# A change to a kernel

A Trainium2 kernel in Tile. Each change is traced through the code before it is run; then its result is given, and at the end why.

## The inputs

The reference program's inputs, by name, type and shape:

~~~text
x: float32 [8, 100, 1024]
ctx_2048: float32 [8, 722, 1024]
L0_attn_Wq: float32 [1024, 1024]
L0_attn_Wk: float32 [1024, 1024]
L0_attn_Wv: float32 [1024, 2048]
L0_attn_Wg: float32 [1024, 2048]
L0_attn_Wo: float32 [2048, 1024]
L0_attn_g_norm_weight: float32 [256]
L0_xattn_wq: float32 [1024, 2048]
L0_xattn_wk: float32 [1024, 512]
L0_xattn_wv: float32 [1024, 512]
L0_xattn_wo: float32 [2048, 1024]
L0_xattn_wk_ctx: float32 [1024, 512]
L0_xattn_wv_ctx: float32 [1024, 512]
L0_xattn_q_norm_w: float32 [128]
L0_xattn_k_norm_w: float32 [128]
L0_ffn_w_gate: float32 [4096, 1024]
L0_ffn_w_up: float32 [4096, 1024]
L0_ffn_w_down: float32 [1024, 4096]
~~~

## The kernel

This version passes the check below.

~~~python
import math
import concourse.bass as bass
import concourse.tile as tile
from concourse import bass_isa, mybir
from concourse.masks import make_identity
from concourse._compat import with_exitstack
F32 = mybir.dt.float32
FR = mybir.dt.float32r
AF = mybir.ActivationFunctionType
ALU = mybir.AluOpType
PSUM = bass.MemoryType.PSUM
DRAM = bass.MemoryType.DRAM
RED = bass_isa.ReduceOp
P = 128
B, T, D = 8, 100, 1024
NB = 4
N = NB * T
KT = D // P
QT = KT // 2
SC, SH = 722, 362
SN = [SH, SC - SH]
NC = 7
ORDER = (6, 5, 0, 1, 2, 3, 4)
C5 = SC - 5 * P
R6 = SC + T - 6 * P
T6 = T - R6
N6 = 4 * R6
NH1 = 8
NKV = 4
NHID = 32
UNITS = NHID // 2
NEG = -1.0e30
LN_EXP = "natural_log_exp_and_others"
@with_exitstack
def decoder_layer(ctx, tc, xT, cT, w1, wo1, w2, wo2, wc, w3, wd, gw, qw, kw, trig, dec, mask, out):
    nc = tc.nc
    def sbuf(name, bufs, side=None):
        return tc.tile_pool(name=name, bufs=bufs, side=side, reuse_waits="tile")
    cp = ctx.enter_context(sbuf("const", 1))
    wp = ctx.enter_context(sbuf("wp", 1))
    dr = ctx.enter_context(tc.tile_pool(name="dr", bufs=1, space=DRAM))
    ps = ctx.enter_context(tc.tile_pool(name="ps", bufs=1, space=PSUM))
    banks = {"a": 3, "s": 4, "v": 1}
    def bank(tag):
        return ps.tile([P, 512], F32, tag=tag, name=tag, bufs=banks[tag])
    def f32(ap):
        return ap.bitcast(F32)
    def bt(ap):
        return ap.rearrange("p (b t) -> p b t", b=NB)
    def split(dst, src):
        split2(dst[:, 0], dst[:, 1], src)
    def split2(hi, lo, src):
        nc.scalar.copy(hi, src)
        nc.vector.tensor_tensor(lo, src, f32(hi), ALU.subtract)
    def load_w(src, w=None, parts=1):
        st = wp.tile([P, KT * P], F32, tag="wst", name="wst", bufs=3)
        if w is None:
            w = wp.tile([P, 2, KT * P], FR, tag="w", name="w", bufs=4)
        for i in range(parts):
            c = slice(i * KT * P // parts, (i + 1) * KT * P // parts)
            nc.sync.dma_start(out=st[:, c], in_=src[:, c])
            split(w[:, :, c], st[:, c])
        return w
    def load_ws(i):
        w = wp.tile([P, 2, KT * P], FR, tag="w", name="w", bufs=4)
        nc.sync.dma_start(out=f32(w), in_=f32(wcd[i]))
        return w
    def mm3(acc, lh, ll, rh, rl, start, stop, chain=False):
        nc.tensor.matmul(acc, lh, rh, start=start, stop=False, skip_group_check=chain)
        nc.tensor.matmul(acc, lh, rl, start=False, stop=False, skip_group_check=chain)
        nc.tensor.matmul(acc, ll, rh, start=False, stop=stop, skip_group_check=chain)
    def mmw(acc, w, k, rh, rl, start, stop):
        c = slice(k * P, (k + 1) * P)
        mm3(acc, w[:, 0, c], w[:, 1, c], rh, rl, start, stop)
    turn = [0]
    def acc_tag():
        turn[0] += 1
        return "as"[turn[0] % 2]
    def proj(w, z, n=N, tag="a"):
        acc = bank(tag)[:, :n]
        for k in range(KT):
            t = z[k // QT]
            mmw(acc, w, k, t[:, 0, k % QT, :n], t[:, 1, k % QT, :n], k == 0, k == KT - 1)
        return acc
    def ln_exp():
        tc.keep_in_program_order(nc.scalar.preload_act_table_set(LN_EXP))
    def inv_root(pool, ss, eps, n=N, pin=False):
        r = pool.tile([P, n], F32, tag="r0", name="r0")
        ln = nc.scalar.activation(r, ss, AF.Ln, bias=eps)
        if pin:
            tc.keep_in_program_order(ln)
        nc.scalar.activation(r, r, AF.Exp, scale=-0.5)
        q = pool.tile([P, n], F32, tag="r1", name="r1")
        nc.scalar.activation(q, r, AF.Square)
        nc.vector.scalar_tensor_tensor(q, ss, eps, q, ALU.add, ALU.mult)
        nc.vector.scalar_tensor_tensor(q, q, 3.0, r, ALU.subtract, ALU.mult)
        return q
    def all_red(pool, x, tag, op=RED.add):
        y = pool.tile([P, N], F32, tag=tag, name=tag)
        nc.gpsimd.partition_all_reduce(y, x, P, op)
        return y
    def rope(pool, acc, cosw, sinw, tag="t1", op=ALU.add):
        t1 = pool.tile([P, N], F32, tag=tag, name=tag)
        t2 = pool.tile([P, N], F32, tag="t2", name="t2")
        h = P // 2
        nc.scalar.copy(t2[0:h], acc[h:P])
        nc.scalar.copy(t2[h:P], acc[0:h])
        nc.vector.tensor_tensor(bt(t1), bt(acc), cosw[:, None, :].to_broadcast([P, NB, T]), ALU.mult)
        nc.vector.tensor_tensor(bt(t2), bt(t2), sinw[:, None, :].to_broadcast([P, NB, T]), ALU.mult)
        nc.vector.tensor_tensor(t1, t1, t2, op)
        return t1
    def tokens_first(pool, acc, copied=True):
        vt = acc
        if copied:
            vt = pool.tile([P, N], F32, tag="vt", name="vt", bufs=1)
            nc.scalar.copy(vt, acc)
        tr = bank("s")
        for b in range(NB):
            nc.tensor.transpose(tr[0:T, b * P:(b + 1) * P], vt[:, b * T:(b + 1) * T], ident)
        return tr[0:T]
    o1d = dr.tile([NH1, P, 2, 2, 2, N], FR, name="o1d")
    qd = dr.tile([NKV, 4, P, B, 2, T], FR, name="qd")
    kd = dr.tile([NKV, P, B, 2, T], FR, name="kd")
    vd = dr.tile([NKV, T, B, 2, P], FR, name="vd")
    o2d = dr.tile([B, P, NKV, 4, 2, T], FR, name="o2d")
    zd = dr.tile([2, P, KT, N], F32, name="zd")
    zd2 = dr.tile([2, P, KT, N], F32, name="zd2")
    wcd = dr.tile([2 * NKV, P, 2, KT * P], FR, name="wcd")
    hd = dr.tile([QT - 1, 7, P, 2, QT, N], FR, name="hd")
    h3d = dr.tile([4, P, 2, QT, N], FR, name="h3d")
    bp = ctx.enter_context(sbuf("big", 2 * KT // QT))
    def big(shape):
        return bp.tile(shape, FR, tag="big", name="big")
    ident = cp.tile([P, P], F32, name="ident")
    make_identity(nc, ident)
    onem = cp.tile([P, P], F32, name="onem")
    nc.vector.memset(onem, 1.0 / D)
    onem7 = cp.tile([P, P], F32, name="onem7")
    nc.vector.memset(onem7, 1.0 / (D - P))
    def const(v, name):
        t = cp.tile([P, 1], F32, name=name)
        nc.vector.memset(t, v)
        return t
    eps_ln = const(1e-5, "eps_ln")
    eps_o = const(256e-5, "eps_o")
    eps_k = const(128e-6, "eps_k")
    rks = []
    for i in range(2):
        rk = cp.tile([P, 6], F32, name=f"rk{i}")
        nc.vector.memset(rk, 1.0)
        rks.append(rk)
    msk = cp.tile([P, 2, T], F32, name="msk")
    wts = cp.tile([P, 4], F32, name="wts")
    gws = cp.tile([P, 2], F32, name="gws")
    kws = cp.tile([P, 1], F32, name="kws")
    tq = cp.tile([P, 2, T], F32, name="tq")
    tk = cp.tile([P, 2, T], F32, name="tk")
    def load_constants(p, trg):
        dcy = p.tile([T, NH1, T], F32, name="dcy", bufs=1)
        nc.sync.dma_start(out=dcy, in_=dec)
        nc.sync.dma_start(out=msk, in_=mask)
        nc.sync.dma_start(out=wts[:, 0:2], in_=gw)
        nc.sync.dma_start(out=wts[:, 2:3], in_=qw)
        nc.sync.dma_start(out=wts[:, 3:4], in_=kw)
        nc.vector.tensor_scalar(gws, wts[:, 0:2], -8.0, None, ALU.mult)
        nc.vector.tensor_scalar(kws, wts[:, 3:4], -0.5 * math.sqrt(P), None, ALU.mult)
        nc.vector.tensor_scalar(tq, trg[:, 2:4], wts[:, 2:3], None, ALU.mult)
        nc.vector.tensor_scalar(tk, trg[:, 2:4], wts[:, 3:4], None, ALU.mult)
        for t in (tq, tk):
            sw = p.tile([P, T], F32, tag="vt", name="sw", bufs=1)
            nc.vector.tensor_copy(sw, t[:, 1])
            nc.vector.tensor_copy(t[0:P // 2, 1], sw[P // 2:P])
            nc.vector.tensor_copy(t[P // 2:P, 1], sw[0:P // 2])
        return dcy
    def out_proj(half, w, load_o, res, yp, ybufs, p, make_z, dst, after=None):
        og = load_o(half)
        y = yp.tile([P, KT, N], F32, tag="y", name="y", bufs=ybufs)
        s1 = p.tile([P, N], F32, tag="s1", name="s1", bufs=2)
        first = 4 if half == 0 else 1
        for ms in [range(first)] + [[m] for m in range(first, KT)]:
            if half == 1 and KT - 1 in ms:
                early = norm_early(y, s1, p)
            accs = [bank(("aaasaaaa", "sssaaass")[half][m])[:, :N] for m in ms]
            for c in range(2):
                for m, acc in zip(ms, accs):
                    wt = load_w(w[m, c])
                    for k in range(KT):
                        kt = c * KT + k
                        rh, rl = og(kt)
                        a = acc if len(rh.shape) == 2 else bt(acc)
                        mmw(a, wt, k, rh, rl, kt == 0, kt == 2 * KT - 1)
            for m, acc in zip(ms, accs):
                rs = yp.tile([P, N], F32, tag="rs", name="rs", bufs=2)
                nc.sync.dma_start(out=rs, in_=res[half, :, m])
                if half == 1 and m == KT - 1:
                    nc.vector.tensor_tensor(rs, rs, early[0], ALU.subtract)
                nc.vector.tensor_tensor(y[:, m], acc, rs, ALU.add)
                if half == 0 or m < KT - 1:
                    add_up(s1, y, m)
        z = make_z(half)
        if half == 0:
            scaled(y, norm_root(y, s1, p), lambda m: dst[half, :, m], z)
        else:
            norm_more(y, early, p, KT - 1)
            norm_late(y, early, p, lambda m: dst[half, :, m], z)
        if after is not None:
            after(half, y)
        return z
    def add_up(s1, y, m):
        if m > 0:
            nc.vector.tensor_tensor(s1, y[:, 0] if m == 1 else s1, y[:, m], ALU.add)
    def squares(y, p, ms):
        s2 = None
        for m in ms:
            sq = p.tile([P, y.shape[2]], F32, tag="sq", name="sq", bufs=2)
            nc.scalar.activation(sq, y[:, m], AF.Square)
            if s2 is None:
                s2 = sq
            else:
                s3 = p.tile([P, y.shape[2]], F32, tag="s2", name="s2", bufs=2)
                nc.vector.tensor_tensor(s3, s2, sq, ALU.add)
                s2 = s3
        return s2
    def scaled(y, r, dst, z=None):
        for m in range(KT):
            nc.vector.scalar_tensor_tensor(y[:, m], y[:, m], -0.5, r, ALU.mult, ALU.mult)
            if z is not None:
                split(z[m // QT][:, :, m % QT], y[:, m])
            nc.sync.dma_start(out=dst(m), in_=y[:, m])
    def norm_root(y, s1, p):
        n = y.shape[2]
        mean = bank("s")[:, :n]
        nc.tensor.matmul(mean, onem, s1, start=True, stop=True)
        for m in range(KT):
            nc.vector.tensor_tensor(y[:, m], y[:, m], mean, ALU.subtract)
        var = bank("v")[:, :n]
        nc.tensor.matmul(var, onem, squares(y, p, range(KT)), start=True, stop=True)
        vs = p.tile([P, n], F32, tag="vs", name="vs")
        nc.scalar.copy(vs, var)
        return inv_root(p, vs, eps_ln, n)
    def norm_early(y, s1, p, first=KT - 1):
        n = y.shape[2]
        mean = bank("s")[:, :n]
        nc.tensor.matmul(mean, onem7, s1, start=True, stop=True)
        f = (KT - 1) / first
        for m in range(first):
            nc.vector.scalar_tensor_tensor(y[:, m], mean, -f, y[:, m], ALU.mult, ALU.add)
        var, delta = bank("v")[:, :n], bank("s")[:, :n]
        nc.tensor.matmul(var, onem, squares(y, p, range(first)), start=True, stop=False, skip_group_check=True)
        return mean, var, f, delta, first
    def norm_more(y, early, p, m):
        _, var, _, delta, first = early
        nc.tensor.matmul(delta, onem, y[:, m], start=m == first, stop=m == KT - 1, skip_group_check=True)
        nc.tensor.matmul(var, onem, squares(y, p, [m]), start=False, stop=m == KT - 1, skip_group_check=True)
    def norm_late(y, early, p, dst, z=None):
        _, var, _, delta, _ = early
        n = y.shape[2]
        vs = p.tile([P, n], F32, tag="vs", name="vs")
        nc.scalar.activation(vs, delta, AF.Square)
        nc.vector.tensor_tensor(vs, var, vs, ALU.subtract)
        r = inv_root(p, vs, eps_ln, n)
        for m in range(KT):
            nc.vector.tensor_tensor(y[:, m], y[:, m], delta, ALU.subtract)
        scaled(y, r, dst, z)
    H = QT * P
    def load_raw(src):
        st = wp.tile([P, KT * P], F32, tag="wst", name="wst", bufs=3)
        if isinstance(src, list):
            for i, s in enumerate(src):
                nc.sync.dma_start(out=st[:, i * H:(i + 1) * H].rearrange("p (u c) -> p u c", u=QT), in_=s)
        else:
            nc.sync.dma_start(out=st, in_=src)
        return st
    def w_split(src, w=None):
        if w is None:
            w = wp.tile([P, 2, KT * P], FR, tag="w", name="w", bufs=4)
        split(w, src)
        return w
    def seven(pool, src0, src1, zb, tags, temp=None, got=None, into=None):
        r0, r1 = load_raw(src0), load_raw(src1)
        a11, a12, a21, a22 = r0[:, :H], r0[:, H:], r1[:, :H], r1[:, H:]
        x, y, z = (bank(t)[:, :N] for t in tags)
        def prod(acc, wt, b, start=True, stop=True):
            t, c = wt
            for k in range(QT):
                e = slice(c * H + k * P, c * H + (k + 1) * P)
                mm3(acc, t[:, 0, e], t[:, 1, e], zb[b][:, 0, k], zb[b][:, 1, k],
                    start and k == 0, stop and k == QT - 1, True)
        def first(acc, name):
            with tc.high_priority():
                if into is not None:
                    nc.vector.tensor_tensor(into[name], acc, into[name], ALU.add)
                    return None
                t = temp()
                nc.scalar.copy(t, acc)
            return t
        def rest(t, acc, name):
            with tc.high_priority():
                t = t if into is None else into[name]
                nc.vector.tensor_tensor(t, acc, t, ALU.add)
            if got is not None:
                got(name, t)
        ta = w_split(r0)
        v = pool.tile([P, 2 * H], F32, tag="ws", name="ws", bufs=1)
        nc.vector.tensor_tensor(v[:, :H], a21, a22, ALU.add)
        nc.vector.tensor_tensor(a21, a11, a21, ALU.subtract)
        nc.vector.tensor_tensor(a11, v[:, :H], a11, ALU.subtract)
        nc.vector.tensor_tensor(v[:, H:], a12, a11, ALU.subtract)
        yield
        prod(x, (ta, 0), "b11")
        p1 = first(x, "c11")
        td = pool.tile([P, 2, H], FR, tag="wd", name="wd", bufs=1)
        split(td, a11)
        yield
        prod(z, (ta, 1), "b21")
        rest(p1, z, "c11")
        tb = w_split(r1)
        yield
        prod(x, (td, 0), "t2", start=False)
        u2 = first(x, "c21")
        yield
        prod(y, (tb, 0), "t3")
        p7 = first(y, "c22")
        tv = w_split(v)
        yield
        prod(x, (tv, 0), "t1", start=False)
        rest(p7, x, "c22")
        yield
        prod(y, (tb, 1), "t4", start=False)
        rest(u2, y, "c21")
        yield
        prod(x, (tv, 1), "b22", start=False)
        if into is not None:
            rest(None, x, "c12")
        else:
            got("c12", x)
    def in_turn(units):
        at = sorted((7 * i + 2 * j, i) for i in range(len(units)) for j in range(-1, 7))
        started = {}
        for _, i in at:
            make, then = units[i]
            if i not in started:
                started[i] = make()
            try:
                next(started[i])
            except StopIteration:
                then()
    with sbuf("l1", 2) as p:
        def temp():
            return p.tile([P, N], F32, tag="tp", name="tp", bufs=10)
        zb = {}
        for half in range(2):
            for j in (1, 2):
                zb["b%d%d" % (j, half + 1)] = big([P, 2, QT, N])
            if half == 0:
                w0 = load_w(w1[0, 0], parts=4)
            for k in range(KT):
                xs = temp()
                nc.sync.dma_start(out=xs, in_=xT[half, :, k])
                split(zb["b%d%d" % (k // QT + 1, half + 1)][:, :, k % QT], xs)
            if half == 0:
                wk0 = load_w(w1[0, 1])
                trg = p.tile([P, 4, T], F32, name="trg", bufs=1)
                nc.sync.dma_start(out=trg, in_=trig)
        x = [[zb["b11"], zb["b21"]], [zb["b12"], zb["b22"]]]
        dcy = load_constants(p, trg)
        def mixed(k):
            if k == 0:
                for name in ("t1", "t2", "t3"):
                    zb[name] = p.tile([P, 2, QT, N], FR, tag="zt", name=name, bufs=3)
            r = {}
            for name, half, kk in (("b11", 0, k), ("b12", 1, k), ("b21", 0, QT + k), ("b22", 1, QT + k)):
                r[name] = temp()
                nc.sync.dma_start(out=r[name], in_=xT[half, :, kk])
            r["t3"] = temp()
            for name, dst, a, b in (("t3", "t3", "b22", "b12"), ("t1", "b12", "b12", "b11"),
                                    ("t2", "b22", "b22", "b12"), ("t4", "b21", "b21", "b22")):
                nc.vector.tensor_tensor(r[dst], r[a], r[b], ALU.subtract)
                if name == "t4":
                    r4.append(r[dst])
                else:
                    split(zb[name][:, :, k], r[dst])
        r4 = []
        HB = ((0, 0), (1, 1), (0, 1), (1, 0))
        qk, v, oo, ss = {}, {}, {}, {}
        def of_qk(half, i, acc):
            qk[half, i] = rope(p, acc, trg[:, 2 * i], trg[:, 2 * i + 1], f"qk{i}", ALU.subtract)
        def of_v(half, blk, acc, copied):
            tr = tokens_first(p, acc, copied)
            v[half, blk] = p.tile([T, NB * P], F32, tag=f"v{blk}", name="vv")
            nc.scalar.copy(v[half, blk], tr)
        def core(h):
            for half in range(2):
                q, k = qk[half, 0], qk[half, 1]
                pf = p.tile([T, NB, T], F32, tag="pf", name="pf")
                s = bt(bank("v")[0:T, :N])
                for b in range(NB):
                    e = slice(b * T, (b + 1) * T)
                    nc.tensor.matmul(s[:, b], k[:, e], q[:, e], start=True, stop=True)
                nc.vector.tensor_tensor(pf, s, dcy[:, h, None, :].to_broadcast([T, NB, T]), ALU.mult)
                ot = p.tile([P, 2, N], F32, tag="ot", name="ot")
                sq = p.tile([P, 2, N], F32, tag="sq", name="sq", bufs=1)
                for blk in range(2):
                    vv = v[half, blk]
                    o = bank("s")[:, :N]
                    for b in range(NB):
                        nc.tensor.matmul(bt(o)[:, b], vv[:, b * P:(b + 1) * P], pf[:, b], start=True, stop=True)
                    nc.scalar.activation(ot[:, blk], o, AF.Copy, scale=gws[:, blk:blk + 1])
                    nc.scalar.activation(sq[:, blk], o, AF.Square)
                nc.vector.tensor_tensor(sq[:, 0], sq[:, 0], sq[:, 1], ALU.add)
                oo[half], ss[half] = ot, all_red(p, sq[:, 0], "ss")
            w = wp.tile([P, 2, KT * P], FR, tag="w", name="w", bufs=4)
            st = load_raw(wc[h])
            nc.scalar.copy(w[:, 0], st)
            nc.scalar.activation(w[:, 1], f32(w[:, 0]), AF.Copy, scale=-1.0)
            nc.sync.dma_start(out=f32(wcd[h]), in_=f32(w))
            nc.gpsimd.dma_start(out=f32(wcd[h])[:, 1], in_=st, accum_op=ALU.add)
        def gated(h, g):
            ln_exp()
            rs = [inv_root(p, ss[half], eps_o, pin=True) for half in range(2)]
            for half, r in enumerate(rs):
                t = oo[half]
                nc.vector.tensor_tensor(t, t, r[:, None, :].to_broadcast([P, 2, N]), ALU.mult)
                for blk in range(2):
                    nc.vector.tensor_tensor(t[:, blk], t[:, blk], g[half, blk], ALU.mult)
                of = p.tile([P, 2, N], FR, tag="of", name="of", bufs=1)
                split2(of, t, t)
                nc.sync.dma_start(out=f32(o1d[h, :, half, :, 0]), in_=f32(of))
                nc.sync.dma_start(out=f32(o1d[h, :, half, :, 1]), in_=t)
        def silu(acc, t=None):
            t = temp() if t is None else t
            nc.scalar.activation(t, acc, AF.Silu)
            return t
        for i in range(2):
            for half in range(2):
                of_qk(half, i, proj((w0, wk0)[i], x[half]))
            mixed(i)
        for blk in range(2):
            w = load_w(w1[0, 2 + blk])
            for half in range(2):
                of_v(half, blk, proj(w, x[half]), True)
            mixed(2 + blk)
        core(0)
        wg = [load_w(w1[0, 4 + blk]) for blk in range(2)]
        gated(0, {(half, blk): silu(proj(wg[blk], x[half])) for half in range(2) for blk in range(2)})
        zb["t4"] = big([P, 2, QT, N])
        for k in range(QT):
            split(zb["t4"][:, :, k], r4[k])
        C = ("c11", "c22", "c21", "c12")
        def unit(h, i, then):
            c = {}
            return (lambda: seven(p, w1[h, i], w1[h, i + 1], zb, "ass", temp, c.__setitem__),
                    lambda: then(h, [(hb, c[name]) for hb, name in zip(HB, C)]))
        def after_qk(h, c):
            for (half, i), acc in c:
                of_qk(half, i, acc)
        def after_v(h, c):
            for (half, blk), acc in c:
                of_v(half, blk, acc, (half, blk) == HB[3])
            core(h)
        def after_g(h, c):
            gated(h, {hb: silu(acc, None if hb == HB[3] else acc) for hb, acc in c})
        in_turn([unit(h, i, then) for h in range(1, NH1) for i, then in ((0, after_qk), (2, after_v), (4, after_g))])
    def load_o1(half):
        t = [big([P, 2, 2, 2, N]) for _ in range(4)]
        for h in range(NH1):
            nc.sync.dma_start(out=f32(t[h // 2][:, h % 2]), in_=f32(o1d[h, :, half]))
        return lambda k: (t[k // 4][:, k // 2 % 2, k % 2, 0], t[k // 4][:, k // 2 % 2, k % 2, 1])
    z1pool = sbuf("z1", 4)
    z1p = z1pool.__enter__()
    with sbuf("ln1", 1) as p:
        z1 = [out_proj(half, wo1, load_o1, xT, p, 2, p, lambda _: [z1p.tile([P, 2, QT, N], FR, tag="z", name="z")
                                                                 for _ in range(2)], zd) for half in range(2)]
    kapool = sbuf("ka", 2, "right")
    ka = kapool.__enter__()
    cz = []
    def load_context(b):
        cz.clear()
        for hf in range(2):
            n = SN[hf]
            z = [big([P, 2, QT, SH]) for _ in range(2)]
            for k in range(0, KT, 2):
                cs = wp.tile([P, KT * P], F32, tag="wst", name="cs", bufs=3)
                cs = cs[:, :2 * n].rearrange("p (k n) -> p k n", k=2)
                nc.sync.dma_start(out=cs, in_=cT[b, :, k:k + 2, hf * SH:hf * SH + n])
                split(z[k // QT][:, :, k % QT:k % QT + 2, :n], cs)
            cz.append(z)
    def context_keys(kv):
        kall = ka.tile([P, 2, SC + T], FR, tag="kall", name="kall")
        wk = load_ws(2 * kv)
        sq = ka.tile([P, SC], F32, tag="ksq", name="ksq", bufs=1)
        ss = ka.tile([P, 6 * P], F32, tag="kss", name="kss", bufs=1)
        row = dr.tile([6, P], F32, tag="row", name="row", bufs=2)
        nc.gpsimd.memset(ss[:, SC:], 1.0)
        def step(hf):
            n, at = SN[hf], slice(hf * SH, hf * SH + SN[hf])
            acc = proj(wk, cz[hf], n)
            nc.scalar.activation(sq[:, at], acc, AF.Square)
            nc.gpsimd.partition_all_reduce(ss[:, at], sq[:, at], P, RED.add)
            nc.scalar.activation(kall[:, 0, at], acc, AF.Copy, scale=kws)
            nc.vector.scalar_tensor_tensor(kall[:, 1, at], acc, kws, f32(kall[:, 0, at]), ALU.mult, ALU.subtract)
            if hf:
                nc.sync.dma_start(out=row.rearrange("c p -> (c p)")[None, :], in_=ss[0:1])
        return step, (kall, row)
    def context_values(kv):
        wv = load_ws(2 * kv + 1)
        vt = ka.tile([P, SC], F32, bufs=1, tag="cvt", name="cvt")
        for hf in range(2):
            copy = nc.scalar.copy if hf == 0 else nc.vector.tensor_copy
            copy(vt[:, hf * SH:hf * SH + SN[hf]], proj(wv, cz[hf], SN[hf]))
        return vt
    early = []
    with sbuf("l2", 2) as p:
        for kv in range(NKV):
            for i0, i1 in ((0, 4), (4, 6)) if kv == 0 else ((0, 2), (2, 4), (4, 6)):
                if (kv, i0) == (0, 4):
                    load_context(0)
                ws = [load_w(w2[kv, i]) for i in range(i0, i1)]
                if (kv, i0) in ((1, 2), (2, 2)):
                    step, kept = context_keys(kv - 1)
                    early.append(kept)
                if (kv, i0) in ((1, 2), (2, 0), (2, 2), (3, 0)):
                    step(i0 == 0)
                for half in range(2):
                    bs = slice(half * NB, (half + 1) * NB)
                    for i in range(i0, i1):
                        acc = proj(ws[i - i0], z1[half], tag=acc_tag())
                        if i == 5:
                            tr = tokens_first(p, acc).rearrange("p (b d) -> p b d", b=NB)
                            vs = p.tile([T, NB, 2, P], FR, tag="vs", name="vs", bufs=1)
                            split2(vs[:, :, 0], vs[:, :, 1], tr)
                            nc.sync.dma_start(out=f32(vd[kv, :, bs]), in_=f32(vs))
                            continue
                        sq = p.tile([P, N], F32, tag="sq", name="sq")
                        nc.scalar.activation(sq, acc, AF.Square)
                        ss = all_red(p, sq, "ss")
                        tb = tq if i < 4 else tk
                        t = rope(p, acc, tb[:, 0], tb[:, 1])
                        r = inv_root(p, ss, eps_k)
                        nc.vector.scalar_tensor_tensor(
                            t, t, -0.5 if i < 4 else -0.5 * math.sqrt(P), r, ALU.mult, ALU.mult)
                        d = p.tile([P, NB, 2, T], FR, tag="d", name="d", bufs=3)
                        split2(d[:, :, 0], d[:, :, 1], bt(t))
                        nc.sync.dma_start(out=f32(qd[kv, i, :, bs] if i < 4 else kd[kv, :, bs]), in_=f32(d))
    z1pool.__exit__(None, None, None)
    y2pool = sbuf("y2", 1)
    y2p = y2pool.__enter__()
    with sbuf("cx", 2) as p, sbuf("c1", 1) as p1:
        ph = p1.tile([P, NC, N], FR, name="ph")
        pl = p1.tile([P, NC, N], FR, name="pl")
        valls = [p1.tile([P, NC, 2, P], FR, name=f"vall{i}") for i in range(2)]
        for t in [ph[:, 0], pl[:, 0]] + [v[:, 6] for v in valls]:
            nc.gpsimd.memset(f32(t), 0.0)
        for b in range(B):
            if b > 0:
                load_context(b)
            for kv in range(NKV):
                if early:
                    kall, row = early.pop(0)
                else:
                    step, (kall, row) = context_keys(kv)
                    step(0)
                    step(1)
                nc.sync.dma_start(out=f32(kall[:, :, SC:]), in_=f32(kd[kv, :, b]))
                vall = valls[kv % 2]
                nc.sync.dma_start(out=f32(vall[C5:P, 5]), in_=f32(vd[kv, 0:P - C5, b]))
                nc.sync.dma_start(out=f32(vall[0:R6, 6]), in_=f32(vd[kv, P - C5:T, b]))
                q = p.tile([P, 4, 2, T], FR, tag="q", name="q")
                nc.sync.dma_start(out=f32(q).rearrange("p h l t -> p h (l t)"),
                                  in_=f32(qd[kv, :, :, b]).rearrange("h p l t -> p h (l t)"))
                vt = context_values(kv)
                for c0, c1, rows in ((0, 3, P), (3, 5, P), (5, 6, C5)):
                    tr = bank("s")
                    for c in range(c0, c1):
                        nc.tensor.transpose(tr[0:rows, (c - c0) * P:(c - c0 + 1) * P], vt[:, c * P:c * P + rows], ident)
                    src = tr[0:rows, 0:(c1 - c0) * P].rearrange("p (c d) -> p c d", d=P)
                    split2(vall[0:rows, c0:c1, 0], vall[0:rows, c0:c1, 1], src)
                rr = p.tile([P, 6], F32, tag="rr", name="rr")
                with nc.allow_non_contiguous_dma("a row turned into a column"):
                    nc.sync.dma_start(out=rr, in_=row.rearrange("c p -> p c"))
                r0 = p.tile([P, 6], F32, tag="rr0", name="rr0")
                nc.scalar.activation(r0, rr, AF.Ln, bias=eps_k)
                nc.scalar.activation(r0, r0, AF.Exp, scale=-0.5)
                r1 = p.tile([P, 6], F32, tag="rr1", name="rr1")
                nc.vector.tensor_tensor(r1, r0, r0, ALU.mult)
                nc.vector.scalar_tensor_tensor(r1, rr, eps_k, r1, ALU.add, ALU.mult)
                rk = rks[kv % 2]
                nc.vector.scalar_tensor_tensor(rk[:, 0:5], r1[:, 0:5], 3.0, r0[:, 0:5], ALU.subtract, ALU.mult)
                nc.vector.scalar_tensor_tensor(rk[0:C5, 5:6], r1[0:C5, 5:6], 3.0, r0[0:C5, 5:6], ALU.subtract, ALU.mult)
                s = p1.tile([P, NC, N], F32, tag="s", name="s")
                mx = p.tile([P, N], F32, tag="mx", name="mx")
                def part(ap, c):
                    ap = bt(ap)
                    return ap[0:R6, :, T6:] if c == 6 else ap
                for j, c in enumerate(ORDER):
                    rows, n, t0 = (R6, N6, T6) if c == 6 else (P, N, 0)
                    sp = bank("s")[0:rows, :n]
                    kh, kl = (kall[:, i, c * P:c * P + rows] for i in range(2))
                    mm3(bt(sp), kh, kl, q[:, :, 0, t0:], q[:, :, 1, t0:], True, True)
                    sc = s[0:rows, j, :n]
                    if c >= 5:
                        nc.vector.scalar_tensor_tensor(
                            bt(sc), bt(sp), rk[:, 5:6] if c == 5 else 1.0,
                            msk[0:rows, c - 5, None, t0:].to_broadcast([rows, 4, T - t0]), ALU.mult, ALU.add)
                    else:
                        nc.scalar.activation(sc, sp, AF.Copy, scale=rk[:, c:c + 1])
                        nc.vector.tensor_tensor(mx, s[:, 1] if j == 2 else mx, sc, ALU.max)
                    if j == 2:
                        m6 = part(mx, 6)
                        nc.vector.tensor_tensor(m6, m6, bt(s[0:R6, 0, :N6]), ALU.max)
                mb = all_red(p, mx, "mb", RED.max)
                sm = p.tile([P, N], F32, tag="mx", name="sm")
                for j0, j1 in ((0, 1), (1, 3), (3, 5), (5, 7)):
                    if j0 == 0:
                        e = s[0:R6, 0, :N6]
                        nc.vector.tensor_tensor(bt(e), bt(e), part(mb, 6), ALU.subtract)
                        hl = ph[0:R6, 0, :N6], pl[0:R6, 0, :N6]
                    else:
                        e = s[:, j0:j1]
                        nc.vector.tensor_tensor(e, e, mb[:, None, :].to_broadcast([P, j1 - j0, N]), ALU.subtract)
                        hl = ph[:, j0:j1], pl[:, j0:j1]
                    nc.scalar.activation(e, e, AF.Exp)
                    split2(*hl, e)
                    for j in range(max(j0, 2), j1):
                        nc.vector.tensor_tensor(sm, s[:, 1] if j == 2 else sm, s[:, j], ALU.add)
                    if j0 == 1:
                        s6 = part(sm, 6)
                        nc.vector.tensor_tensor(s6, s6, bt(s[0:R6, 0, :N6]), ALU.add)
                sb = all_red(p, sm, "mb")
                ov = bank("v")[:, :N]
                for j in (1, 0, 2, 3, 4, 5, 6):
                    c = ORDER[j]
                    n = N6 if c == 6 else N
                    o = bt(ov)[:, :, T6:] if c == 6 else bt(ov)
                    mm3(o, vall[:, c, 0], vall[:, c, 1], bt(ph[:, j, :n]), bt(pl[:, j, :n]),
                        j == 1, j == NC - 1)
                r = p.tile([P, N], F32, bufs=1, tag="r0", name="r0")
                nc.scalar.activation(r, sb, AF.Ln)
                nc.scalar.activation(r, r, AF.Exp, scale=-1.0)
                nc.vector.tensor_tensor(sb, sb, r, ALU.mult)
                nc.vector.scalar_tensor_tensor(r, sb, 2.0, r, ALU.subtract, ALU.mult)
                of = p.tile([P, N], F32, bufs=1, tag="ofs", name="ofs")
                nc.vector.scalar_tensor_tensor(of, ov, -1.0, r, ALU.mult, ALU.mult)
                oh = p.tile([P, 4, 2, T], FR, bufs=1, tag="oh", name="oh")
                split2(oh[:, :, 0], oh[:, :, 1], bt(of))
                nc.sync.dma_start(out=f32(o2d[b, :, kv]), in_=f32(oh))
    def load_o2(half):
        t = [big([P, NB, 4, 2, T]) for _ in range(NKV)]
        for g in range(NKV):
            nc.sync.dma_start(
                out=f32(t[g]).rearrange("p b h l t -> p b (h l t)"),
                in_=f32(o2d[half * NB:(half + 1) * NB, :, g]).rearrange("b p h l t -> p b (h l t)"))
        return lambda k: (t[k // 4][:, :, k % 4, 0], t[k // 4][:, :, k % 4, 1])
    kapool.__exit__(None, None, None)
    fp = ctx.enter_context(sbuf("fp", 1, "right"))
    z2p = ctx.enter_context(sbuf("z2", 1, "right"))
    zb = {}
    def z_tile():
        return z2p.tile([P, 2, QT, N], FR, tag="z", name="z", bufs=3)
    def f_tile():
        return fp.tile([P, 2, QT, N], FR, tag="f", name="f")
    b12 = f_tile()
    def make_z2(half):
        return [b12 if half == 1 else z_tile(), z_tile()]
    def after2(half, y):
        if half == 0:
            return
        for name in ("t1", "t2", "t3", "t4"):
            zb[name] = big([P, 2, QT, N])
        def put(name, j, a, b):
            t = y2p.tile([P, N], F32, tag="mix", name="mix", bufs=3)
            nc.vector.tensor_tensor(t, a, b, ALU.subtract)
            split(zb[name][:, :, j], t)
            return t
        for j in range(QT):
            r = []
            for k in (j, QT + j):
                r.append(y2p.tile([P, N], F32, tag="rs", name="rs", bufs=2))
                nc.sync.dma_start(out=r[-1], in_=zd2[0, :, k])
            t2 = put("t2", j, y[:, QT + j], put("t1", j, y[:, j], r[0]))
            put("t3", j, y[:, QT + j], y[:, j])
            put("t4", j, r[1], t2)
    with sbuf("lnp2", 1) as p:
        z2 = [out_proj(half, wo2, load_o2, zd, y2p, 1, p, make_z2, zd2, after2) for half in range(2)]
    zb["b11"], zb["b21"], zb["b22"] = z2[0][0], z2[0][1], z2[1][1]
    sppool = sbuf("sp", 1, "right")
    sp = sppool.__enter__()
    def temp():
        return sp.tile([P, N], F32, tag="s", name="s", bufs=10)
    C = ("c11", "c12", "c21", "c22")
    ws = [[load_w(w3[i, part]) for part in range(2)] for i in range(2)]
    gs = {}
    for half in range(2):
        for i in range(2):
            ag, au = (proj(w, z2[half], tag=acc_tag()) for w in ws[i])
            t = temp()
            nc.scalar.activation(t, ag, AF.Silu)
            nc.vector.tensor_tensor(t, t, au, ALU.mult)
            gs[C[2 * i + half]] = t
    y2pool.__exit__(None, None, None)
    ffpool = sbuf("ff", 1)
    ff = ffpool.__enter__()
    ORDER7 = ("b11", "b21", "b22", "t1", "t3", "t2", "t4")
    gates, hid = {}, {}
    def gated_block(u, name, acc):
        if u not in hid:
            hid[u] = ff.tile([P, 4, N], F32, tag="r", name="r")
        r = hid[u]
        at = r[:, C.index(name)]
        if acc is None:
            nc.vector.tensor_copy(at, gs[name])
        else:
            nc.vector.tensor_tensor(at, acc, gates[u, name], ALU.mult)
        done[u] = done.get(u, 0) + 1
        if done[u] == 4:
            combine(u, r)
    done = {}
    def combine(u, r):
        h = ff.tile([P, 7, N], FR, tag="h", name="h")
        q, j = u // QT, u % QT
        if q == QT - 1:
            split2(h[:, 0:4], r, r)
            nc.sync.dma_start(out=f32(h3d[:, :, 0, j]).rearrange("c p n -> p c n"), in_=f32(h[:, 0:4]))
            nc.sync.dma_start(out=f32(h3d[:, :, 1, j]).rearrange("c p n -> p c n"), in_=r)
            return
        t = ff.tile([P, 4, N], F32, tag="t", name="t")
        pairs = r.rearrange("p (i x) n -> p i x n", x=2)
        nc.vector.tensor_tensor(t[:, 0:2], pairs[:, :, 1], r[:, 0:2], ALU.subtract)
        nc.vector.tensor_tensor(t[:, 2], r[:, 3], t[:, 0], ALU.subtract)
        nc.vector.tensor_tensor(t[:, 3], r[:, 2], t[:, 2], ALU.subtract)
        split2(h[:, 3:7], t, t)
        split2(h[:, 1:3], r[:, 2:4], r[:, 2:4])
        split2(h[:, 0], r[:, 0], r[:, 0])
        to = lambda a, b, l: f32(hd[q, a:b, :, l, j]).rearrange("c p n -> p c n")
        nc.sync.dma_start(out=to(0, 7, 0), in_=f32(h))
        nc.sync.dma_start(out=to(0, 1, 1), in_=r[:, 0:1])
        nc.sync.dma_start(out=to(1, 3, 1), in_=r[:, 2:4])
        nc.sync.dma_start(out=to(3, 7, 1), in_=t)
    def gate_unit(u):
        def got(name, acc):
            t = temp() if name == "c12" else acc
            nc.scalar.activation(t, acc, AF.Silu)
            gates[u, name] = t
        return lambda: seven(fp, w3[2 * u, 0], w3[2 * u + 1, 0], zb, "ass", temp, got), lambda: None
    def up_unit(u):
        return (lambda: seven(fp, w3[2 * u, 1], w3[2 * u + 1, 1], zb, "ass", temp,
                              lambda name, acc: gated_block(u, name, acc)), lambda: after_up(u))
    pools = []
    def after_up(u):
        if u == QT:
            load_chunk(0, down_order[:1])
        elif u == UNITS - 2:
            load_y(fp)
        elif u == UNITS - 1:
            ffpool.__exit__(None, None, None)
            sppool.__exit__(None, None, None)
            load_y(ctx.enter_context(sbuf("yy", 1)))
            pools.append(sbuf("hk", 1))
            hk = pools[0].__enter__()
            hk_slots.append(lambda: hk.tile([P, 2, QT, N], FR, tag="h", name="h", bufs=2))
            slots[0:0] = hk_slots * 2
    slots = [f_tile, z_tile, z_tile] + [lambda: big([P, 2, QT, N])] * 4 + [z_tile]
    down_order = ("b11", "b21", "t2", "t3", "t1", "t4", "b22")
    chunk, hk_slots = {}, []
    y2 = []
    def next_slot():
        slots.append(slots.pop(0))
        return slots[-1]()
    def load_chunk(q, names):
        for name in names:
            chunk[q, name] = next_slot()
            nc.sync.dma_start(out=f32(chunk[q, name]), in_=f32(hd[q, ORDER7.index(name)]))
    def load_y(pool):
        for _ in range(2):
            m = 2 * len(y2)
            y2.append(pool.tile([P, 2, 2 * N], F32, tag="y", name="y", bufs=2))
            for half in range(2):
                nc.sync.dma_start(out=y2[-1][:, :, half * N:(half + 1) * N], in_=zd2[half, :, m:m + 2])
    class rows:
        shape = (P, KT, N)
        def __init__(self, half):
            self.at = slice(half * N, (half + 1) * N)
        def __getitem__(self, key):
            return y2[key[1] // 2][:, key[1] % 2, self.at]
    def down_w(q, m):
        w = wd[q * QT:(q + 1) * QT, m // QT].rearrange("u p c -> p u c")
        c = m % QT * 2 * P
        return [w[:, :, c + i * P:c + (i + 1) * P] for i in range(2)]
    def down_unit(q, m):
        def make():
            if m == 0 and q == 0:
                load_chunk(0, down_order[1:])
            z = {name: chunk[q, name] for name in ORDER7}
            into = {"c%d%d" % (i + 1, j + 1): y2[m // 2][:, i, j * N:(j + 1) * N] for i in range(2) for j in range(2)}
            return seven(fp, down_w(q, m), down_w(q, m + 1), z, "ass", into=into)
        def then():
            if m != 2:
                return
            if q < QT - 2:
                load_chunk(q + 1, down_order)
            else:
                for half in range(2):
                    z3.append([next_slot() for _ in range(2)])
                    for i in range(2):
                        nc.sync.dma_start(out=f32(z3[half][i]), in_=f32(h3d[2 * i + half]))
        return make, then
    for name in C:
        gated_block(0, name, None)
    z3 = []
    in_turn([unit(u) for u in range(1, UNITS) for unit in (gate_unit, up_unit)]
            + [down_unit(q, m) for q in range(QT - 1) for m in range(0, KT, 2)])
    pools[0].__exit__(None, None, None)
    slots = [slot for slot in slots if slot not in hk_slots]
    ln_exp()
    with sbuf("ln3", 2, "right") as lnp:
        ws = []
        for half in range(2):
            y = rows(half)
            s1 = lnp.tile([P, N], F32, tag="s1", name="s1", bufs=2)
            early = None
            for m in range(KT):
                if half == 0:
                    w = None
                    if m >= QT:
                        w = next_slot().rearrange("p l k n -> p l (k n)")[:, :, :KT * P]
                    ws.append(w_split(load_raw(down_w(QT - 1, m)), w))
                elif m == KT - 2:
                    early = norm_early(y, s1, lnp, m)
                acc = proj(ws[m], z3[half], tag=acc_tag())
                if early:
                    nc.vector.scalar_tensor_tensor(y[:, m], early[0], -early[2], y[:, m], ALU.mult, ALU.add)
                nc.vector.tensor_tensor(y[:, m], y[:, m], acc, ALU.add)
                if early:
                    norm_more(y, early, lnp, m)
                else:
                    add_up(s1, y, m)
            dst = lambda m, half=half: out[:, m, half * N:(half + 1) * N]
            if half == 0:
                scaled(y, norm_root(y, s1, lnp), dst)
            else:
                norm_late(y, early, lnp, dst)
def _chunks(w, n):
    import numpy as np
    K, M = w.shape
    a = w.reshape(K // (n * P), n, P, M // P, P)
    return np.ascontiguousarray(a.transpose(3, 0, 2, 1, 4)).reshape(M // P, K // (n * P), P, n * P)
def _constants():
    import numpy as np
    inv = 1.0 / 10000.0 ** (np.arange(0, P, 2, dtype=np.float32) / np.float32(P))
    fr = np.arange(T, dtype=np.float32)[:, None] * inv.astype(np.float32)[None, :]
    cos, sin = np.cos(fr).T, np.sin(fr).T
    c = np.concatenate([cos, cos], 0)
    s = np.concatenate([sin, -sin], 0)
    sc = np.float32(P ** -0.5)
    trig = np.stack([c * sc, s * sc, c, s], 1).astype(np.float32)
    gamma = 1.0 - np.exp2(-5.0 - np.arange(NH1, dtype=np.float64))
    i = np.arange(T)
    diff = i[None, :] - i[:, None]
    d = np.where(diff[None] >= 0, np.exp2(np.log2(gamma)[:, None, None] * np.maximum(diff, 0)[None]), 0.0)
    dec = np.ascontiguousarray(d.transpose(1, 0, 2)).astype(np.float32)
    own = np.where(diff < 0, np.float32(NEG), np.float32(0.0)).astype(np.float32)
    mask = np.zeros((P, 2, T), np.float32)
    mask[C5:, 0] = own[:P - C5]
    mask[:R6, 1] = own[P - C5:]
    return trig, dec, mask
def kernel(**inputs):
    import numpy as np
    import concourse.bacc as bacc
    from concourse.bass_utils import run_bass_kernel_spmd as run
    a = {k: np.asarray(v) for k, v in inputs.items()}
    xT = a["x"].reshape(2, N, KT, P).transpose(0, 3, 2, 1)
    cT = a["ctx_2048"].reshape(B, SC, KT, P).transpose(0, 3, 2, 1)
    q, k, v, g = (_chunks(a["L0_attn_W" + c], KT)[:, 0] for c in "qkvg")
    w1 = np.concatenate([q[:, None], k[:, None], v.reshape(NH1, 2, P, -1), g.reshape(NH1, 2, P, -1)], 1)
    wo1 = _chunks(a["L0_attn_Wo"], KT)
    q, k, v = (_chunks(a["L0_xattn_w" + c], KT)[:, 0] for c in "qkv")
    w2 = np.concatenate([q.reshape(NKV, 4, P, -1), k[:, None], v[:, None]], 1)
    wo2 = _chunks(a["L0_xattn_wo"], KT)
    k, v = (_chunks(a["L0_xattn_w%s_ctx" % c], KT)[:, 0] for c in "kv")
    wc = np.stack([k, v], 1).reshape(2 * NKV, P, -1)
    g, u = (_chunks(a["L0_ffn_w_" + c].T, KT)[:, 0] for c in ("gate", "up"))
    w3 = np.stack([g, u], 1)
    wd = _chunks(a["L0_ffn_w_down"].T, 2).reshape(2, QT, UNITS, P, 2 * P).transpose(2, 0, 3, 1, 4)
    wd = wd.reshape(UNITS, 2, P, KT * P)
    gw = a["L0_attn_g_norm_weight"].reshape(2, P).T
    qw = a["L0_xattn_q_norm_w"].reshape(P, 1)
    kw = a["L0_xattn_k_norm_w"].reshape(P, 1)
    trig, dec, mask = _constants()
    ins = dict(xT=xT, cT=cT, w1=w1, wo1=wo1, w2=w2, wo2=wo2, wc=wc, w3=w3, wd=wd, gw=gw, qw=qw, kw=kw,
               trig=trig, dec=dec, mask=mask)
    nc = bacc.Bacc("TRN2", target_bir_lowering=False, num_devices=1)
    arrays, args = {}, []
    for name, arr in ins.items():
        arr = np.ascontiguousarray(arr)
        arrays["in_" + name] = arr
        args.append(nc.dram_tensor("in_" + name, arr.shape, mybir.dt.from_np(arr.dtype), kind="ExternalInput").ap())
    args.append(nc.dram_tensor("out_y", (P, KT, 2 * N), F32, kind="ExternalOutput").ap())
    with tile.TileContext(nc, schedule_with_timeline_sim=True) as tc:
        decoder_layer(tc, *args)
    r = run(nc, [arrays], core_ids=[0])
    y = np.asarray(r.results[0]["out_y"])
    return np.ascontiguousarray(y.reshape(P, KT, B, T).transpose(2, 3, 1, 0)).reshape(B, T, D)
~~~

## The check

Each version is built for the chip and then run in the instruction-level simulator with its race detector on. The run must end, and the outputs must be finite and agree with the reference within bounds. A version can fail by a data race, a semaphore race, a deadlock, NaN or inf, wrong values, a read of memory that it has not written, or a refusal by the build. The simulator fills memory that was never written with NaN and refuses most reads of bytes that still belong to an earlier tile. Tile gives a tile its slot at its first write; tiles of one tag take their slots in the order in which the code first writes them, while other ready work may be reordered; a deadlock over slots is found when the kernel is built. The race detector takes semaphore waits and drains, with what follows from them, as order. Queue order serves between TensorE's matmuls and transposes, except in the row-tile case below; on another engine it does not order a compute instruction's write after an earlier compute instruction's read, whatever the distance. It also counts as data races, when nothing orders them, two engines on one PSUM bank and 32-partition quadrant, reads included; two matmuls from different row tiles of one tiling mode into one bank and quadrant; and two Pool instructions in which different Q7 cores both read or both write the same 16 partitions, the cores being counted from each operand's start partition. A wait on an engine's compute instruction covers its earlier compute instructions. Most reads of SBUF or PSUM bytes last written under another tensor's name are refused, padding included.

## Change 1, to the kernel above

~~~diff
--- before.py
+++ after.py
@@ -118,7 +118,8 @@
         for b in range(NB):
             nc.tensor.transpose(tr[0:T, b * P:(b + 1) * P], vt[:, b * T:(b + 1) * T], ident)
         return tr[0:T]
-    o1d = dr.tile([NH1, P, 2, 2, 2, N], FR, name="o1d")
+    o1d = dr.tile([QT, P, 2, 2, 2, N], FR, name="o1d")
+    o1m = dr.tile([7, P, QT, N], F32, name="o1m")
     qd = dr.tile([NKV, 4, P, B, 2, T], FR, name="qd")
     kd = dr.tile([NKV, P, B, 2, T], FR, name="kd")
     vd = dr.tile([NKV, T, B, 2, P], FR, name="vd")
@@ -423,10 +424,25 @@
                 nc.vector.tensor_tensor(t, t, r[:, None, :].to_broadcast([P, 2, N]), ALU.mult)
                 for blk in range(2):
                     nc.vector.tensor_tensor(t[:, blk], t[:, blk], g[half, blk], ALU.mult)
+                if h >= QT:
+                    continue
                 of = p.tile([P, 2, N], FR, tag="of", name="of", bufs=1)
                 split2(of, t, t)
                 nc.sync.dma_start(out=f32(o1d[h, :, half, :, 0]), in_=f32(of))
                 nc.sync.dma_start(out=f32(o1d[h, :, half, :, 1]), in_=t)
+            if h < QT:
+                return
+            b1, b2 = oo[0], oo[1]
+            t1, t2, t4, t3 = g[0, 0], g[1, 1], g[0, 1], b2[:, 0]
+            nc.vector.tensor_tensor(t1, b2[:, 0], b1[:, 0], ALU.subtract)
+            nc.vector.tensor_tensor(t3, b2[:, 1], b2[:, 0], ALU.subtract)
+            nc.vector.tensor_tensor(t2, b2[:, 1], t1, ALU.subtract)
+            nc.vector.tensor_tensor(t4, b1[:, 1], t2, ALU.subtract)
+            to = lambda a, n: o1m[a:a + n, :, h - QT].rearrange("c p n -> p c n")
+            nc.sync.dma_start(out=to(0, 2), in_=b1)
+            nc.sync.dma_start(out=to(2, 2), in_=b2)
+            for i, t in enumerate((t1, t2, t4)):
+                nc.sync.dma_start(out=o1m[4 + i, :, h - QT], in_=t)
         def silu(acc, t=None):
             t = temp() if t is None else t
             nc.scalar.activation(t, acc, AF.Silu)
@@ -461,16 +477,78 @@
         def after_g(h, c):
             gated(h, {hb: silu(acc, None if hb == HB[3] else acc) for hb, acc in c})
         in_turn([unit(h, i, then) for h in range(1, NH1) for i, then in ((0, after_qk), (2, after_v), (4, after_g))])
-    def load_o1(half):
-        t = [big([P, 2, 2, 2, N]) for _ in range(4)]
-        for h in range(NH1):
-            nc.sync.dma_start(out=f32(t[h // 2][:, h % 2]), in_=f32(o1d[h, :, half]))
-        return lambda k: (t[k // 4][:, k // 2 % 2, k % 2, 0], t[k // 4][:, k // 2 % 2, k % 2, 1])
     z1pool = sbuf("z1", 4)
     z1p = z1pool.__enter__()
+    def z1_tile():
+        return z1p.tile([P, 2, QT, N], FR, tag="z", name="z")
+    class halfrows:
+        def __init__(self, tiles, half):
+            self.tiles, self.at, self.shape = tiles, slice(half * N, (half + 1) * N), (P, KT, N)
+        def __getitem__(self, key):
+            return self.tiles[key[1] // 2][:, key[1] % 2, self.at]
+    def by_eight(y, w, og, half, s1, p):
+        early = None
+        for m in range(KT):
+            if half == 1 and m == KT - 1:
+                early = norm_early(y, s1, p)
+            wt = load_w(w(m))
+            acc = bank(acc_tag())[:, :N]
+            for k in range(KT):
+                rh, rl = og(k)
+                a = acc if len(rh.shape) == 2 else bt(acc)
+                mmw(a, wt, k, rh, rl, k == 0, k == KT - 1)
+            if early:
+                nc.vector.scalar_tensor_tensor(y[:, m], early[0], -early[2], y[:, m], ALU.mult, ALU.add)
+            nc.vector.tensor_tensor(y[:, m], y[:, m], acc, ALU.add)
+            if half == 1 and not early:
+                add_up(s1, y, m)
+            yield early
     with sbuf("ln1", 1) as p:
-        z1 = [out_proj(half, wo1, load_o1, xT, p, 2, p, lambda _: [z1p.tile([P, 2, QT, N], FR, tag="z", name="z")
-                                                                 for _ in range(2)], zd) for half in range(2)]
+        yt = [p.tile([P, 2, 2 * N], F32, name=f"y{i}") for i in range(QT)]
+        ys = [halfrows(yt, half) for half in range(2)]
+        s1 = [p.tile([P, N], F32, tag="s1", name="s1", bufs=2) for _ in range(2)]
+        def load_o1(half):
+            t = [big([P, 2, 2, 2, N]) for _ in range(2)]
+            for h in range(QT):
+                nc.sync.dma_start(out=f32(t[h // 2][:, h % 2]), in_=f32(o1d[h, :, half]))
+            return lambda k: (t[k // 4][:, k // 2 % 2, k % 2, 0], t[k // 4][:, k // 2 % 2, k % 2, 1])
+        def load_rows(half):
+            for i in range(QT):
+                nc.sync.dma_start(out=yt[i][:, :, half * N:(half + 1) * N], in_=xT[half, :, 2 * i:2 * i + 2])
+        OPS = ("b11", "b21", "t3", "b22", "t1", "t2", "t4")
+        with sbuf("op1", 1) as op:
+            zb = {}
+            tiles = {"b11": lambda: op.tile([P, 2, QT, N], FR, name="ob"), "b22": lambda: big([P, 2, QT, N]),
+                     "t4": lambda: big([P, 2, QT, N])}
+            og = load_o1(0)
+            eight = by_eight(ys[0], lambda m: wo1[m, 0], og, 0, s1[0], p)
+            next(eight)
+            load_rows(0)
+            for name in ("b11", "b21", "t2", "t3", "t1", "t4", "b22"):
+                z = zb[name] = tiles.get(name, z1_tile)()
+                nc.sync.dma_start(out=f32(z[:, 1]), in_=o1m[OPS.index(name)])
+                next(eight)
+                split2(z[:, 0], z[:, 1], f32(z[:, 1]))
+            load_rows(1)
+            og = load_o1(1)
+            def rows_unit(m):
+                def w(mm):
+                    v = wo1[mm, 1].rearrange("p (h b c) -> p b h c", b=2, c=P)
+                    return [v[:, i] for i in range(2)]
+                into = {"c%d%d" % (i + 1, j + 1): yt[m // 2][:, i, j * N:(j + 1) * N]
+                        for i in range(2) for j in range(2)}
+                def then():
+                    for i in (m, m + 1):
+                        add_up(s1[0], ys[0], i)
+                return lambda: seven(op, w(m), w(m + 1), zb, "ass", into=into), then
+            in_turn([rows_unit(m) for m in range(0, KT, 2)])
+        z1 = [[z1_tile() for _ in range(2)]]
+        scaled(ys[0], norm_root(ys[0], s1[0], p), lambda m: zd[0, :, m], z1[0])
+        for early in by_eight(ys[1], lambda m: wo1[m, 0], og, 1, s1[1], p):
+            pass
+        z1.append([z1_tile() for _ in range(2)])
+        norm_more(ys[1], early, p, KT - 1)
+        norm_late(ys[1], early, p, lambda m: zd[1, :, m], z1[1])
     kapool = sbuf("ka", 2, "right")
     ka = kapool.__enter__()
     cz = []
~~~

### Trace

1. Hunks in order.
 - `o1d` shrinks from `NH1` to `QT` heads, and a DRAM tile `o1m` [7, P, QT, N] F32 appears.
 - `gated`: heads 4 to 7 skip the `of` split. They form t1, t2, t3, t4 in the `oo` and gate tiles and send seven operands to `o1m`.
 - `load_o1` and the two `out_proj` calls on `wo1` go. New names are `z1_tile`, `halfrows`, `by_eight`, the `yt` tiles, the pool `op1`, and `rows_unit` over `seven`. Tags touched are `z`, `big`, `s1`, `ob`, `ws`, `wd`, `wst`, `w` and banks a, s, v.

2. `o1d` indices. Writes go to `o1d[h, ...]` after `if h >= QT: continue`, so h is 0 to 3. Reads run `for h in range(QT)` into `t[h // 2][:, h % 2]`, two big tiles. `og(k)` for k = 0..7 takes `t[k // 4]`, so t[0] or t[1]. In bounds, and `wo1[m, 0]` covers the same eight k tiles, heads 0 to 3.

3. Are the mixes in `gated` right? `oo[half]` holds two blocks, so b1 = (b11, b21) and b2 = (b12, b22). t1 = b12 - b11 lands in `g[0, 0]`. t3 = b22 - b12 lands in `b2[:, 0]` after t1 has consumed b12. t2 = b22 - t1 and t4 = b21 - t2 match the formulas in `mixed`. The gates are read in the loop before they are overwritten, and for h ≥ 4 all are SBUF temps: `silu` moves the PSUM one, HB[3] = (1, 0), to a temp, and the others come through `temp()` in `seven`. The operands are legal for VectorE.

4. Does the naming agree on reload? `to(0, 2)` stores b11, b21; `to(2, 2)` stores t3, b22; rows 4, 5, 6 are t1, t2, t4. `OPS` lists b11, b21, t3, b22, t1, t2, t4, so the order agrees. Shapes: `o1m[i]` is [P, QT, N], and `z[:, 1]` is the same. `split2(z[:, 0], z[:, 1], f32(z[:, 1]))` writes hi first, then lo in place over the identical pattern; the first reader of `z[:, 1]` follows the DMA that writes it.

5. Weights. `wo1[mm, 1]` is [P, 1024] with columns (h, b, c). `v[:, i]` is [P, 4, 128], which `load_raw` puts at `st[:, i * H:...]`. So a11 is row block m with block 0, a12 with block 1, and k in zb counts heads 4 to 7. `into` maps c11, c12, c21, c22 to row m + i and half j of `yt[m // 2]`, the same place `halfrows.__getitem__` addresses. This closes.

6. Space, since the total is close. const: 1536 for three [P, P] tiles, 2400 for msk, tq, tk, and 256 for the padded small tiles, 4192. wp: 12288 + 32768 = 45056. big: 4 × 12800 = 51200. z1: 51200. ln1: yt 25600, s1 3200, sq 3200, s2 3200, vs, r0, r1 4800, giving 40000. op1: ob 12800, ws 4096, wd 4096, giving 20992. Sum 212640 bytes. The Trainium skill's page on SBUF leaves about 208 KiB of 224 after the descriptor scratch, about 212,800, so about 200 bytes remain. As a cross-check, the l1 phase sums by the same method to 212832 and builds.

7. Slots. Tag `z` has 4: b21, t2, t3, t1 are first written there, then z1[0] and z1[1] after the products end. Tag `big` has 4: two for `load_o1(0)`, then t4 and b22. `load_o1(1)` needs the first two back. Their readers are all of `eight`: one `next` before the loop and seven inside make m = 0..7, so all eight are traced by then. No slot cycle appears.

8. Now the contents of y at each `next(eight)`. The lines are:
 `og = load_o1(0)`, `eight = by_eight(ys[0], ...)`, `next(eight)`, `load_rows(0)`.
 A generator runs to its first yield. For m = 0, half 0, that body does `load_w(w(0))`, takes a bank, issues the 24 matmuls, skips the `if early` line, and then executes
 `nc.vector.tensor_tensor(y[:, m], y[:, m], acc, ALU.add)`
 before `yield early`. So the question is who writes `ys[0][:, 0]` = `yt[0][:, 0, 0:400]` before this read.

9. Writers of yt[0]: its `p.tile([P, 2, 2 * N], ...)` call writes nothing, and no memset exists. The residual DMA is inside `load_rows(0)`, called on the line after `next(eight)`. `load_rows(1)` and `rows_unit` come later still. In code order, the order from which Tile derives dependencies, the add is the first instruction to touch yt[0], reading it and taking its slot by its own write. The DMA for i = 0 is then a later write to the same bytes and is ordered after the add, not before it. Reordering cannot repair this.

10. What lies there? z1 occupies the 51200 bytes after the common 100448, so `y0` starts near 151648, inside the range that l1's tiles filled up to 212832. The read therefore meets bytes last written under l1 tensors' names, or NaN where none wrote. This is a certain fault on any schedule. Were it tolerated, `load_rows(0)` would then overwrite row 0 with plain `xT`, losing heads 0 to 3's share for output tile 0 of half 0. The values would also be wrong.

11. Other trips: the second `next` is m = 1 and reads `yt[0][:, 1]`, loaded by then; m = 7 reads `yt[3]`, also loaded. Half 1 is clean, because `load_rows(1)` precedes `in_turn` and `by_eight(ys[1], ...)`. Only m = 0 of half 0 is affected.

12. Norm and PSUM. For half 0, `then` adds rows m and m + 1 into `s1[0]` after the unit's last update. For half 1, `norm_early` at m = 7 has first = 7, f = 1, and `onem7` divides by 896, which agrees. mean and delta hold two s banks, var holds v, and `acc` fits the remainder.

13. Weighing: the operand algebra, slots and space close, the latter by about 200 bytes. The certain fault is the read of `yt[0][:, 0]` before `load_rows(0)`, which comes earlier than any value comparison. The forecast is a refused read of unwritten memory or an earlier tile's bytes; wrong values in row 0 would come second.

Verdict before the run: it reads memory that it has not written, or goes out of bounds (chance of passing: 3 in 100).

### Result

The version read memory that it had not written, or went out of bounds.

~~~text
RuntimeError: Attempt to read data for sbuf tensor y0_4316 (id: 528) accessed memory that's potentially conflicting with
  - t2_280 (line 371, id: 53)
~~~

## Trying a fix

Steps 8 to 10 found this fault. The tensor y0_4316 is `yt[0]`, read by the add of m = 0; t2_280, at line 371, is the `zt` tile that `mixed` names t2. The residual DMA must be traced before the first `next(eight)`.

~~~diff
--- before.py
+++ after.py
@@ -523,6 +523,6 @@
             og = load_o1(0)
             eight = by_eight(ys[0], lambda m: wo1[m, 0], og, 0, s1[0], p)
+            load_rows(0)
             next(eight)
-            load_rows(0)
             for name in ("b11", "b21", "t2", "t3", "t1", "t4", "b22"):
                 z = zb[name] = tiles.get(name, z1_tile)()
~~~

With `load_rows(0)` first, four DMAs write half 0 of all four `yt` tiles before any add reads them, and row 0 keeps its share of heads 0 to 3. Half 1 was already in order. No tile is added, so the spare bytes and the slot counts stand. The remaining risk is a fault in the seven products or the norms that the refused read hid; their operand order, row mapping and sums close when traced. Chance of passing: 90 in 100.

The patched version passed the check.

The pass confirms that the first add into `yt[0]` now has its residual, and that the slots and the rest of the change hold in the simulator; the patched version was not run on a chip. The patch cures the fault and keeps the whole change. It gives up only a place in code order: the four row loads now stand ahead of the first `wo1` weight load.

## Why change 1 failed

The deciding rule, that most reads of an earlier tile's bytes are refused, comes from the check: a tile call writes nothing, so an in-place add needs an earlier write to its bytes. Before the change `out_proj` loaded each residual row into `rs` and then wrote `y[:, m]` from `acc` and `rs`, so `y` was never read before it was written.

A chip would be harmed too (not run). By the code, the add takes stale bytes, and `load_rows(0)`, a later write, then replaces row 0 with plain `xT`, dropping the share of heads 0 to 3 from output tile 0 of half 0.

The trace in hindsight. Steps 8 and 9 decided it, and both hold. Recounted: 24 matmuls for m = 0, the sum of 212640 bytes with about 200 left, 212832 for l1, and 151648 for the start of `y0`. Step 10 offered earlier tiles' bytes or NaN; the message settles it as an earlier tile's. The second fault it named, row 0 overwritten by `xT`, is absent from the patched version, where the load precedes the add. That version keeps the same tiles and pools, so its pass also bears out that the space of step 6 fits and that the slots of step 7 form no cycle.

To carry over. When an accumulation is moved into a Python generator and its initial load stays with the caller, run the body to the first `yield` and check that the load is issued before the first in-place add.
